# A change to a kernel

A Trainium2 kernel in raw Bass. Each change is traced through the code before it is run; then its result is given, and at the end why.

## The reference

~~~python
import numpy as np
import jax
import jax.numpy as jnp
def _softmax(x, axis=-1):
    return jax.nn.softmax(x, axis=axis)
def _gelu(x):
    return jax.nn.gelu(x, approximate=True)
def _silu(x):
    return jax.nn.silu(x)
def _sigmoid(x):
    return jax.nn.sigmoid(x)
def _layernorm(x, axis=-1, eps=1e-05):
    m = jnp.mean(x, axis=axis, keepdims=True)
    v = jnp.var(x, axis=axis, keepdims=True)
    return (x - m) / jnp.sqrt(v + eps)
def _scatter_add(tgt, idx, src, axis=0):
    return tgt.at[idx].add(src)
def _segment_sum(src, seg, n):
    return jax.ops.segment_sum(src, seg, n)
kernel_name = 'mk_adaln_ffn_d1_seqx_r2_fff9f0'
def setup_inputs(seed: int=0):
    np.random.seed(seed)
    _w = jnp.asarray
    def _rec_inputs():
        import jax
        import jax.numpy as jnp
        _rk = jax.random.key(seed)
        x = -0.0003929 + 0.9999 * jax.random.normal(jax.random.fold_in(_rk, 1), (4, 1024, 512), jnp.float32)
        _lenS = 1024 - jax.random.randint(jax.random.fold_in(_rk, 7), (4,), 0, max(1, 1024 // 4) + 1, jnp.int32)
        _lenS2 = 1024 - jax.random.randint(jax.random.fold_in(_rk, 8), (4,), 0, max(1, 1024 // 4) + 1, jnp.int32)
        cond_256 = -0.0209273 + 1.04763 * jax.random.normal(jax.random.fold_in(_rk, 11), (4, 128), jnp.float32)
        return (x, cond_256)
    x, cond_256 = _rec_inputs()
    def _L0_cond_setup():
        import jax, jax.numpy as jnp
        import numpy as np
        EPS = 1e-08
        def hamilton(q1, q2):
            w1, x1, y1, z1 = (q1[..., i, :] for i in range(4))
            w2, x2, y2, z2 = (q2[..., i, :] for i in range(4))
            w = w1 * w2 - x1 * x2 - y1 * y2 - z1 * z2
            x = w1 * x2 + x1 * w2 + y1 * z2 - z1 * y2
            y = w1 * y2 - x1 * z2 + y1 * w2 + z1 * x2
            z = w1 * z2 + x1 * y2 - y1 * x2 + z1 * w2
            return jnp.stack([w, x, y, z], axis=-2)
        def _normalize(q):
            return q / jnp.sqrt(jnp.sum(q * q, axis=0, keepdims=True) + EPS)
        key = jax.random.key(seed)
        k1, k2, k3, k4 = jax.random.split(key, 4)
        B, T, d_model = (4, 2048, 512)
        quat_dim = d_model // 4
        x = jax.random.normal(k1, (B, T, d_model), dtype=jnp.float32)
        q_left = jax.random.normal(k2, (4, quat_dim), dtype=jnp.float32)
        q_right = jax.random.normal(k3, (4, quat_dim), dtype=jnp.float32)
        spectral_gate = jax.random.uniform(k4, (1, 1, 1, quat_dim), dtype=jnp.float32)
        return {'x': x, 'q_left': q_left, 'q_right': q_right, 'spectral_gate': spectral_gate}
    _L0_cond_all = _L0_cond_setup()
    _L0_cond_in = {k: v for k, v in _L0_cond_all.items() if k in ('q_right', 'spectral_gate')}
    del _L0_cond_all
    def _L0_ffn_setup():
        import jax, jax.numpy as jnp
        import numpy as np
        E = 8
        K = 2
        D = 512
        H = 2048
        CAP_FACTOR = 1.0
        key = jax.random.key(seed)
        ks = jax.random.split(key, 5)
        x = jax.random.normal(ks[0], (4, 1024, D), jnp.float32)
        gate_w = jax.random.normal(ks[1], (E, D), jnp.float32) * 0.02
        fc1_w = jax.random.normal(ks[2], (E, H, D), jnp.float32) * 0.02
        fc1_b = jnp.zeros((E, 1, H), jnp.float32)
        fc2_w = jax.random.normal(ks[3], (E, H, D), jnp.float32) * 0.02
        fc2_b = jnp.zeros((E, 1, D), jnp.float32)
        return {'x': x, 'gate_w': gate_w, 'fc1_w': fc1_w, 'fc1_b': fc1_b, 'fc2_w': fc2_w, 'fc2_b': fc2_b}
    _L0_ffn_all = _L0_ffn_setup()
    _L0_ffn_in = {k: v for k, v in _L0_ffn_all.items() if k in ('gate_w', 'fc1_w', 'fc1_b', 'fc2_w', 'fc2_b')}
    del _L0_ffn_all
    return {'x': x, 'cond_256': cond_256, 'L0_cond_q_right': _L0_cond_in['q_right'], 'L0_cond_spectral_gate': _L0_cond_in['spectral_gate'], 'L0_ffn_gate_w': _L0_ffn_in['gate_w'], 'L0_ffn_fc1_w': _L0_ffn_in['fc1_w'], 'L0_ffn_fc1_b': _L0_ffn_in['fc1_b'], 'L0_ffn_fc2_w': _L0_ffn_in['fc2_w'], 'L0_ffn_fc2_b': _L0_ffn_in['fc2_b']}
def reference(x, cond_256, L0_cond_q_right, L0_cond_spectral_gate, L0_ffn_gate_w, L0_ffn_fc1_w, L0_ffn_fc1_b, L0_ffn_fc2_w, L0_ffn_fc2_b):
    import jax
    import jax.numpy as jnp
    def _L0_cond_ref(x, q_left, q_right, spectral_gate):
        import jax, jax.numpy as jnp
        import numpy as np
        EPS = 1e-08
        def hamilton(q1, q2):
            w1, x1, y1, z1 = (q1[..., i, :] for i in range(4))
            w2, x2, y2, z2 = (q2[..., i, :] for i in range(4))
            w = w1 * w2 - x1 * x2 - y1 * y2 - z1 * z2
            x = w1 * x2 + x1 * w2 + y1 * z2 - z1 * y2
            y = w1 * y2 - x1 * z2 + y1 * w2 + z1 * x2
            z = w1 * z2 + x1 * y2 - y1 * x2 + z1 * w2
            return jnp.stack([w, x, y, z], axis=-2)
        def _normalize(q):
            return q / jnp.sqrt(jnp.sum(q * q, axis=0, keepdims=True) + EPS)
        B, T, d_model = x.shape
        quat_dim = d_model // 4
        x_quat = x.reshape(B, T, 4, quat_dim)
        x_spectral = jnp.fft.fft(x_quat, axis=1)
        x_filtered = jnp.fft.ifft(x_spectral * spectral_gate, axis=1).real.astype(x.dtype)
        q_left_n = _normalize(q_left)
        q_right_n = _normalize(q_right)
        conj_sign = jnp.array([1.0, -1.0, -1.0, -1.0], dtype=x.dtype)[:, None]
        q_right_conj = q_right_n * conj_sign
        x_right = hamilton(x_filtered, q_right_conj)
        x_rotated = hamilton(q_left_n, x_right)
        return x_rotated.reshape(B, T, d_model)
    def _L0_ffn_ref(x, gate_w, fc1_w, fc1_b, fc2_w, fc2_b):
        import jax, jax.numpy as jnp
        import numpy as np
        E = 8
        K = 2
        D = 512
        H = 2048
        CAP_FACTOR = 1.0
        B, S, Dm = x.shape
        xf = x.reshape(-1, Dm)
        N = xf.shape[0]
        cap = int(K * CAP_FACTOR * ((N + E - 1) // E))
        logits = xf @ gate_w.T
        scores = jax.nn.softmax(logits, axis=-1)
        topv, topi = jax.lax.top_k(scores, K)
        gates = topv / jnp.sum(topv, axis=-1, keepdims=True)
        offset = jnp.zeros((E,), jnp.int32)
        locs = []
        for j in range(K):
            mask = jax.nn.one_hot(topi[:, j], E, dtype=jnp.int32)
            loc_in = jnp.cumsum(mask, axis=0) - 1 + offset[None, :]
            locs.append(jnp.take_along_axis(loc_in, topi[:, j:j + 1], axis=1)[:, 0])
            offset = offset + mask.sum(axis=0)
        loc = jnp.stack(locs, axis=1)
        valid = loc < cap
        flat_idx = jnp.where(valid, topi * cap + loc, 0)
        w = valid.astype(xf.dtype)
        disp = jnp.zeros((E * cap, Dm), xf.dtype)
        disp = disp.at[flat_idx.reshape(-1)].add((xf[:, None, :] * w[:, :, None]).reshape(-1, Dm))
        de = disp.reshape(E, cap, Dm)
        h = jax.nn.relu(jnp.einsum('ecd,ehd->ech', de, fc1_w) + fc1_b)
        eo = jnp.einsum('ech,ehd->ecd', h, fc2_w) + fc2_b
        gathered = eo.reshape(E * cap, Dm)[flat_idx]
        out = jnp.sum(gathered * (gates * w)[:, :, None], axis=1)
        return out.reshape(B, S, Dm)
    x = x + _L0_ffn_ref(_L0_cond_ref(x, cond_256, L0_cond_q_right, L0_cond_spectral_gate), L0_ffn_gate_w, L0_ffn_fc1_w, L0_ffn_fc1_b, L0_ffn_fc2_w, L0_ffn_fc2_b)
    return x
_drawn_inputs = setup_inputs
def setup_inputs(seed=0):
    import zlib
    import numpy as np
    out = dict(_drawn_inputs(seed))
    spreads = {'L0_ffn_fc1_b': (0.0, 0.1), 'L0_ffn_fc2_b': (0.0, 0.1)}
    factors = {}
    for name, (base, spread) in spreads.items():
        noise = np.random.default_rng([zlib.crc32(name.encode()), seed]).standard_normal(out[name].shape)
        drawn = base * np.exp(spread * noise) if base else spread * noise
        out[name] = jnp.asarray(drawn.astype(out[name].dtype))
    for name, factor in factors.items():
        out[name] = (out[name] * factor).astype(out[name].dtype)
    return out
~~~

## The kernel

This version passes the check below. Parts that the changes do not touch are left out, as marked.

~~~python
from contextlib import ExitStack
import concourse.bass as bass
from concourse import mybir
F32 = mybir.dt.float32
F32R = mybir.dt.float32r
I32 = mybir.dt.int32
BF16 = mybir.dt.bfloat16
ACT = mybir.ActivationFunctionType
ALU = mybir.AluOpType
X = mybir.AxisListType.X
ds = bass.ds
P = 128
def program(nc, x, cond, q_right, spectral, gate_w, fc1_w, fc1_b, fc2_w, fc2_b, out):
    B, S, D = x.shape
    E, H, _ = fc1_w.shape
    TOKENS = B * S
    TOPK = 2
    CAP = TOPK * (TOKENS // E)
    Q = D // P
    TJ = TOKENS // P
    HT = H // P
    SLAB = 512
    SB = SLAB // P
    BLOCKS = E * CAP // P
    GROUPS = HT // 2
    STEPS = 2 * HT
    UNIT = SLAB // 2
    XC = 4
    CHUNKS = TJ // XC
    XBUF = 4
    LAG = 3
    UNITS = CHUNKS * Q
    JH = TJ // 2
    BLK = 32
    W1_DMAS = P // BLK
# ... lines 36 to 42 stand in the diff
    NEXT_ORDER = (B11, T1, T2, B21, T3, T4, B22)
    BANK_C11, BANK_P5 = 1, 2
    EO = (4, 0)
# ... lines 46 to 57 left out
    table_dram = nc.dram_tensor("table_dram", [E * CAP, RECORD], F32, kind="Internal").ap()
    ctx = ExitStack()
    with ctx:
        def sb(name, shape, dt=F32, where=ctx):
            return where.enter_context(nc.sbuf_tensor(name, shape, dt))
        def sem(name):
            return ctx.enter_context(nc.semaphore(name))
# ... lines 65 to 68 left out
        scatter_row = sb("scatter_row", [P, BLOCKS], I32)
        records = sb("records", [P, TOPK * TJ * 2 + RECORD])
        slot_row = sb("slot_row", [P, TOPK * TJ], I32)
        table = sb("table", [P, BLOCKS, 2])
# ... lines 73 to 77 left out
        early = ExitStack()
# ... lines 79 to 81 left out
        token1 = sb("token1", [P, BLOCKS], where=early)
# ... lines 83 to 86 left out
        tot = sb("tot", [P, TOPK * E], where=early)
# ... lines 88 to 96 left out
        before = sb("before", [P, P], where=early)
# ... lines 98 to 127 left out
        rot_terms = sb("rot_terms", [P, Q, Q, Q], where=early)
        gwT = sb("gwT", [P, Q, E], where=early)
        grot = sb("grot", [P, Q, E], where=early)
# ... lines 131 to 137 stand in the diff
        yc_lo = sb("yc_lo", [P, 7, 2, SLAB], F32R)
        w2_hi = sb("w2_hi", [P, 3, D], F32R)
        w2_lo = sb("w2_lo", [P, 3, D], F32R)
        h1 = sb("h1", [P, HT, SLAB])
        yfull = sb("yfull", [P, Q, 2 * SLAB])
        h_hi = sb("h_hi", [P, 3, SLAB], F32R)
        h_lo = sb("h_lo", [P, 3, SLAB], F32R)
# ... lines 145 to 155 left out
        ps = ctx.enter_context(nc.psum_tensor("ps", [P, 8, SLAB], F32))
        eo = ps[:, 0:Q, :]
        hp = ps[:, 4:6, :]
        wp_all = ps[:, 6, :]
        xp_all = ps[:, 7, :]
# ... lines 161 to 166 stand in the diff
        b1_ps = wp_all[:, P:P + E * HT]
        small_in, gw_in, b1_in = sem("small_in"), sem("gw_in"), sem("b1_in")
        x_in0 = [sem(f"x_in0_{q}") for q in range(Q)]
        x_in = [x_in0] + [[sem(f"x_in{c}_{n}") for n in range(2 if c == 1 else 1)] for c in range(1, CHUNKS)]
# ... lines 171 to 178 left out
        logitsT_kept, logits_T = sem("logitsT_kept"), sem("logits_T")
        part_ready = sem("part_ready")
# ... lines 181 to 187 stand in the diff
        tables_ready, signs_ready = sem("tables_ready"), sem("signs_ready")
        dve_chain = sem("dve_chain")
        w1_T, w1_sums, w1_hi_ready, w1_ready = sem("w1_T"), sem("w1_sums"), sem("w1_hi_ready"), sem("w1_ready")
        w2_hi_ready, w2_ready = sem("w2_hi_ready"), sem("w2_ready")
# ... lines 192 to 203 left out
        h_hi_ready, h_ready = sem("h_hi_ready"), sem("h_ready")
        bits_set, eo_seeded = sem("bits_set"), sem("eo_seeded")
        fc2_step, eo_done = sem("fc2_step"), sem("eo_done")
# ... lines 207 to 212 left out
        def version(N):
            e, n = N // STEPS, N % STEPS
            return e * VERSIONS + (n if n < HT else n - KEPT)
# ... lines 216 to 218 left out
        def load_cut(eng, to, rows_128, arrived):
            cut = rows_128.rearrange("(hq r) (k dq c) -> dq r k hq c", r=BLK, k=Q, c=BLK)
            for dq in range(W1_DMAS):
                part = to[dq * BLK:(dq + 1) * BLK, :].rearrange("r (k hq c) -> r k hq c", k=Q, c=BLK)
                eng.dma_start(part, cut[dq]).then_inc(arrived, 16)
        def await_step(eng, N):
            if N % HT == HT - 1:
                eng.wait_ge(eo_done, SB * (N // HT + 1))
# ... lines 227 to 230 left out
        def _(sp):
# ... lines 232 to 237 left out
            for n in range(2):
                half = slice(n * D // 2, (n + 1) * D // 2)
                sp.dma_start(x_all[:, XC:2 * XC, half], x_tiles[:, XC:2 * XC, half]).then_inc(x_in[1][n], 16)
            for c in range(2, CHUNKS):
                tiles = slice(XC * c, XC * (c + 1))
                sp.dma_start(x_all[:, tiles, :], x_tiles[:, tiles, :]).then_inc(x_in[c][0], 16)
# ... lines 244 to 250 left out
            def load_w2(v):
                if v >= 3:
                    sp.wait_ge(w2_ready, v - 2)
# ... lines 254 to 256 left out
            def cut_x(V):
                sp.wait_ge(cut_out[V % 2], 16 * (V // 2 + 1))
                for bb in range(2):
                    load_cut(sp, x_blk[:, V % 2 * 2 + bb, :], slots_dram[V % 2, bb], cut_in[V % 2])
# ... lines 261 to 263 left out
            for c in range(CHUNKS):
                tiles = slice(XC * c, XC * (c + 1))
                for arrived in x_in[c]:
                    sp.wait_ge(arrived, 16)
# ... lines 268 to 272 left out
            cut_x(1)
            for e in range(E):
                last = e == E - 1
                for g in range(GROUPS):
                    G, N = e * GROUPS + g, e * STEPS + 2 * g
                    if e and not last and g == 2:
                        cut_x(4 * e + 3)
                    if e and e < E - 2 and g == 5:
                        cut_x(4 * e + 4)
                    if e and e < E - 2 and g == 6:
# ... lines 283 to 294 stand in the diff
                    N = e * STEPS + HT + tile
                    if tile >= KEPT and version(N) + 3 < E * VERSIONS:
                        load_w2(version(N) + 3)
                    if e == 0 and tile == 6:
                        cut_x(4)
                    if e == 0 and tile == 11:
                        cut_x(5)
                    if e and e < E - 2 and tile == 11:
                        cut_x(4 * e + 6)
        @block.gpsimd
        def _(pool):
            chain = [0]
            def link(ins):
                chain[0] += 1
                ins.then_inc(pool_chain, 1)
                pool.wait_ge(pool_chain, chain[0])
            link(pool.memset(ident[:, :], 0.0))
            pool.affine_select(out=ident[:, :], in_=ident[:, :], compare_op=ALU.not_equal, fill=1.0, base=0,
                               pattern=[[-1, P]], channel_multiplier=1).then_inc(consts_ready, 1)
            link(pool.memset(sign[:, :, :, :], 1.0))
            NEGATIVE = (((0, 1), (0, 2), (0, 3), (1, 2), (2, 3), (3, 1)), ((1, 0), (1, 2), (2, 0), (2, 3), (3, 0), (3, 1)))
            for a in range(2):
                for i, j in NEGATIVE[a]:
                    ins = pool.memset(sign[:, a, i, j:j + 1], -1.0)
            ins.then_inc(signs_ready, 1)
            pool.iota(part_i[:, :], pattern=[[0, 1]], base=0, channel_multiplier=TJ)
            pool.iota(j1[:, :], pattern=[[1, TJ]], base=1, channel_multiplier=0, allow_small_or_imprecise_dtypes=True)
# ... lines 322 to 340 stand in the diff
            pool.wait_ge(exps_ready, 1)
            link(pool.tensor_tensor(ex_sums[:, :, 0:4], ex[:, :, 0:4], ex[:, :, 4:8], ALU.add))
            link(pool.tensor_tensor(ex_sums[:, :, 4:6], ex_sums[:, :, 0:2], ex_sums[:, :, 2:4], ALU.add))
            pool.wait_ge(counts_ready, 1)
            pool.tensor_tensor(gate_parts[:, 0, :], v2, mx, ALU.subtract).then_inc(shifted, 1)
            link(pool.tensor_tensor(gate_parts[:, 2, :], ex_sums[:, :, 4], ex_sums[:, :, 5], ALU.add))
            pool.tensor_scalar(gate_parts[:, 2, :], gate_parts[:, 2, :], 1.0, None, ALU.add).then_inc(sums_made, 1)
# ... lines 348 to 352 left out
            pool.indirect_dma_start(
                rows[:, SB - 1, :], None, x_rows,
                bass.IndirectOffsetOnAxis(ap=part_i[:, 0:1], axis=0)).then_inc(idle_in, 16)
            pool.wait_ge(idle_in, 16)
# ... lines 357 to 375 left out
            def finish_records():
# ... lines 377 to 393 left out
                for k in range(TOPK):
                    ins = pool.tensor_tensor(record_parts[:, k, :, 1], gate_parts[:, 3 + k, :], gate_parts[:, 5, :], ALU.mult)
                ins.then_inc(records_ready, 1)
                pool.wait_ge(records_ready, 1)
            def scatter_records(columns):
                for c in columns:
                    pool.indirect_dma_start(
                        table_dram, bass.IndirectOffsetOnAxis(ap=slot_row[:, c:c + 1], axis=0),
                        records[:, 2 * c:2 * c + RECORD], None, bounds_check=E * CAP - 1, oob_is_err=False).then_inc(records_out, 16)
# ... lines 403 to 408 left out
            def scatter_rows(s):
                for b in range(SB):
                    at = SB * s + b
                    pool.wait_ge(sums_ready, at + 1)
                    pool.indirect_dma_start(
                        out_rows, bass.IndirectOffsetOnAxis(ap=scatter_row[:, at:at + 1], axis=0),
                        slab_rows[s % 2][:, b, :], None, bounds_check=TOKENS - 1, oob_is_err=False).then_inc(rows_out, 16)
                pool.wait_ge(rows_out, 16 * SB * (s + 1))
            def load_b2(e):
                if e:
# ... lines 419 to 425 stand in the diff
            store_x(0)
            load_b2(0)
# ... lines 428 to 439 left out
            pool.wait_ge(records_out, 16 * TOPK * TJ)
            for e in range(E):
                pool.dma_start(table[:, NB * e:NB * (e + 1), :],
                               table_dram[CAP * e:CAP * (e + 1), 0:2].rearrange("(p n) a -> p n a", n=NB)).then_inc(table_in, 16)
# ... lines 444 to 446 left out
            for e in range(E):
# ... lines 448 to 458 left out
                pool.wait_ge(h_ready, e * STEPS + HT + SB)
# ... lines 460 to 466 left out
        def _(act):
# ... lines 468 to 493 left out
            for k in range(2 * Q):
                ins = act.activation(diag[:, k, :], ident[:, :], ACT.Copy, scale=rot[:, k // Q, k % Q:k % Q + 1])
# ... lines 496 to 517 left out
            def y_high(e, slot, made, src):
                act.wait_ge(rotated, rotated_by(e, 1, 3 if e else 6))
                if made:
                    act.wait_ge(yt_done, 4 * e + made)
                if e:
                    act.wait_ge(p3_done, GROUPS * e)
                act.activation(yc_hi[:, slot, :, :], src, ACT.Copy).then_inc(yc_hi_ready, 1)
            y11, y12 = yfull[:, 0:2, 0:SLAB], yfull[:, 0:2, SLAB:2 * SLAB]
            y21, y22 = yfull[:, 2:4, 0:SLAB], yfull[:, 2:4, SLAB:2 * SLAB]
# ... lines 527 to 536 left out
            def seed_c11(G):
                e, g = G // GROUPS, G % GROUPS
                act.wait_ge(p1_done, G + 1)
                if g:
                    act.wait_ge(h_ready, e * STEPS + 2 * g - 1)
# ... lines 542 to 548 left out
            def keep_c11(N):
# ... lines 550 to 552 left out
                act.activation(h_hi[:, N % 3, :], ps[:, BANK_C11, :], ACT.Relu).then_inc(h_hi_ready, 1)
# ... lines 554 to 557 left out
            act.wait_ge(out_init, 16 * CHUNKS)
# ... lines 559 to 572 left out
            act.activation(yc_hi[:, B21, :, :], y21, ACT.Copy).then_inc(yc_hi_ready, 1)
            seed_c11(0)
            y_high(0, T2, 2, y11)
            y_high(0, T1, 1, t1)
            y_high(0, T3, 3, y12)
            act.wait_ge(records_ready, 1)
            for e in range(E):
                last = e == E - 1
                for g in range(GROUPS):
                    G, N = e * GROUPS + g, e * STEPS + 2 * g
# ... lines 583 to 595 stand in the diff
                    if last:
                        slab = None
                    if G:
                        w2_high(N)
                    if slab is not None:
                        first_of_slab(e + 1, slab, (0, 1))
                    act.wait_ge(p7_done, G + 1)
                    if G:
                        act.wait_ge(h_ready, N - (HT if g == 0 else 0))
# ... lines 605 to 615 left out
                    else:
                        act.wait_ge(c21_kept, G)
                        seed_eo(2 * e + 1, 0)
                        act.wait_ge(h_ready, N + 1)
# ... lines 620 to 627 left out
                    act.activation(h_hi[:, (N + 1) % 3, :], running(G), ACT.Relu, bias=odd_bias).then_inc(h_hi_ready, 1)
# ... lines 629 to 666 left out
        def _(dve):
            chain = [0]
            def link(ins):
                chain[0] += 1
                ins.then_inc(dve_chain, 1)
                dve.wait_ge(dve_chain, chain[0])
# ... lines 673 to 751 left out
            for k, (v, w, from_) in enumerate(((mx, w1m, lg[:, :, :]), (v2, w2m, score[:, :, :]))):
# ... lines 753 to 758 left out
                if k == 0:
                    dve.scalar_tensor_tensor(score[:, :, :], hot_k, -1e30, lg[:, :, :], ALU.mult, ALU.add).then_inc(masked, 1)
# ... lines 761 to 765 left out
            dve.tensor_copy(tot[:, :], cnt[:, :, TJ - 1]).then_inc(counts_ready, 1)
# ... lines 767 to 782 left out
            def block_table(k):
                hot_b, hot_t, hot_q = tables01[k]
                numbers = value[:, 1:NB + 1, :].unsqueeze(1).to_broadcast([P, TJ // 2, NB, 2])
                dve.tensor_tensor(hot_t[:, :, :, :], numbers, of_pairs(n_f[:, k, :], TJ // 2, NB), ALU.is_equal).then_inc(hot_t_ready, 1)
                dve.wait_ge(hot_t_ready, k + 1)
                dve.tensor_tensor(hot_q[:, :, 0, :, :], hot_t[:, :, :, :], of_pairs(j1[:, :], TJ // 2, NB), ALU.mult)
            def row_table(k, part, parts):
                hot_b, hot_t, hot_q = tables01[k]
                m = TJ // 2 // parts
                pairs = slice(part * m, (part + 1) * m)
                numbers = value[:, :, :].unsqueeze(1).to_broadcast([P, m, P, 2])
                dve.tensor_tensor(hot_b[:, pairs, :, :], numbers, of_pairs(p_f[:, k, 2 * part * m:2 * (part + 1) * m], m, P),
                                  ALU.is_equal).then_inc(hots_ready, 1)
            def make_scores():
                e2, sm, s1, s2_, both = (gate_parts[:, n, :] for n in range(1, 6))
                dve.wait_ge(sums_made, 1)
                dve.wait_ge(exps_ready, 2)
                link(dve.reciprocal(s1, sm))
# ... lines 801 to 810 stand in the diff
                row_table(0, part, 4)
            block_table(1)
# ... lines 813 to 820 left out
            def w2_low(N):
                v = version(N)
                dve.wait_ge(w2_hi_ready, v + 1)
                dve.tensor_tensor(w2_lo[:, v % 3, :], w2_raw[:, v % 3, :], w2_hi[:, v % 3, :].bitcast(F32), ALU.subtract
                                  ).then_inc(w2_ready, 1)
            y11, y12 = yfull[:, 0:2, 0:SLAB], yfull[:, 0:2, SLAB:2 * SLAB]
            y21, y22 = yfull[:, 2:4, 0:SLAB], yfull[:, 2:4, SLAB:2 * SLAB]
            def y_sum(e, n):
# ... lines 829 to 833 left out
                if n == 1:
                    dve.wait_ge(yt_done, 4 * e + 1)
                    dve.wait_ge(yc_ready, y_ready(e, B11))
                    dve.tensor_tensor(y11, y22, t1, ALU.subtract).then_inc(yt_done, 1)
                if n == 2:
                    dve.wait_ge(yt_done, 4 * e + 1)
                    dve.tensor_tensor(y12, y22, y12 if e else ps[:, 4:6, :], ALU.subtract).then_inc(yt_done, 1)
                if n == 3:
                    dve.wait_ge(yt_done, 4 * e + 2)
                    dve.wait_ge(yc_ready, y_ready(e, B21))
                    dve.tensor_tensor(y21, y21, y11, ALU.subtract).then_inc(yt_done, 1)
# ... lines 845 to 860 left out
            def rotate(e, t, j):
# ... lines 862 to 864 left out
                for i in range(Q):
                    y = yfull[:, i, t * SLAB:(t + 1) * SLAB].rearrange("p (b n) -> p b n", b=SB)
                    ins = dve.scalar_tensor_tensor(y, x_turned[:, :, j, :], rot[:, i, j:j + 1], y, ALU.mult, ALU.add)
                ins.then_inc(rotated, 1)
            def rotate_ps(u):
                for n, j in enumerate((2, 3, 1)):
                    if n:
                        dve.wait_ge(rotated, 3 * u + n)
                    for i in range(Q):
# ... lines 874 to 876 left out
                        ins = dve.scalar_tensor_tensor(y, xth[:, 4 * u + j, :], rot[:, i, j:j + 1], y, ALU.mult, ALU.add)
                    ins.then_inc(rotated, 1)
            def rotate_half(u):
                dve.wait_ge(x_kept, u - 1)
                for n, j in enumerate((1, 2, 3)):
                    if n:
                        dve.wait_ge(rotated, 3 * u + n)
                    for i in (2, 3):
# ... lines 885 to 887 left out
                        ins = dve.scalar_tensor_tensor(y, x_upper[:, u - 2, j, :], rot[:, i, j:j + 1], y, ALU.mult, ALU.add)
                    ins.then_inc(rotated, 1)
            def low_of(N, full):
                dve.wait_ge(h_hi_ready, N + 1)
                dve.scalar_tensor_tensor(h_lo[:, N % 3, :], full, 0.0, h_hi[:, N % 3, :].bitcast(F32), ALU.max, ALU.subtract
                                         ).then_inc(h_ready, 1)
            def read_table():
                after = slice(2 * NB, BLOCKS)
# ... lines 896 to 901 stand in the diff
                                         ).then_inc(tables_ready, 1)
            def add_rows(s, blocks):
                dve.wait_ge(rows_in, 16 * SB * (s + 1))
                for b in blocks:
                    at = SB * s + b
                    to = slab_rows[s % 2][:, b, :]
                    dve.wait_ge(eo_done, at + 1)
                    dve.scalar_tensor_tensor(to, ps[:, EO[s % 2] + b, :], table[:, at, 1:2], to, ALU.mult, ALU.add
# ... lines 910 to 933 left out
            def keep_c22(G, bias):
                dve.wait_ge(p5_done, G + 1)
                dve.wait_ge(s3_ready, G + 1)
                dve.scalar_tensor_tensor(h1[:, 2 * (G % GROUPS) + 1, :], ps[:, BANK_P5, :], bias, s3[:, :],
                                         ALU.add, ALU.add).then_inc(c22_done, 1)
            def keep_c12(G, bias):
                dve.wait_ge(p3_done, G + 1)
                dve.wait_ge(s2_ready, G + 1)
                dve.scalar_tensor_tensor(h1[:, 2 * (G % GROUPS), :], ps[:, BANK_P5, :], bias, s2[:, :],
                                         ALU.add, ALU.add).then_inc(c12_done, 1)
            def low_of_c21(N):
                dve.wait_ge(h_hi_ready, N + 1)
                dve.wait_ge(c21_kept, N // STEPS * GROUPS + N % STEPS // 2 + 1)
                dve.tensor_tensor(h_lo[:, N % 3, :], s3[:, :], h_hi[:, N % 3, :].bitcast(F32), ALU.subtract
                                  ).then_inc(h_ready, 1)
# ... lines 949 to 1044 left out
        def _(pe):
# ... lines 1046 to 1049 left out
            for q in range(Q):
                ins = pe.transpose(gw_ps[:, q * E:(q + 1) * E], gw_nat[:, q * P:(q + 1) * P], ident[0:E, 0:E])
            ins.then_inc(small_T, 1)
# ... lines 1053 to 1064 left out
            def turn_logits(g):
                pe.wait_ge(logitsT_kept, g + 1)
                for t in range(XC):
                    at = (g * XC + t) * 2 * E
                    ins = pe.transpose(xp_all[:, at:at + 2 * E], logitsT[:, g % 2, t * P:(t + 1) * P],
                                       ident[0:2 * E, 0:2 * E])
                ins.then_inc(logits_T, 1)
            for u in range(UNITS + LAG):
                if u < UNITS:
                    if u < Q:
                        pe.wait_ge(x_in0[u], 16)
                    elif u % Q == 0:
                        pe.wait_ge(x_in[u // Q][0], 16)
                    elif u == Q + Q // 2:
                        pe.wait_ge(x_in[1][1], 16)
                    for t in range(XC):
                        ins = pe.transpose(eo[:, u % Q, t * P:(t + 1) * P],
                                           x_all[:, (u // Q) * XC + t, (u % Q) * P:(u % Q + 1) * P], ident[:, :])
                    ins.then_inc(xT_ps, 1)
# ... lines 1084 to 1091 left out
            turn_logits(CHUNKS - 1)
            pe.wait_ge(b1_in, 16)
            pe.transpose(b1_ps, b1_nat[:, :], ident[:, :]).then_inc(b1_T, 1)
            pe.wait_ge(consts_ready, 3)
# ... lines 1096 to 1101 stand in the diff
                for part in range(parts):
                    pe.wait_ge(hots_ready, before_k + part + 1)
                    for j in range(part * TJ // parts, (part + 1) * TJ // parts):
                        ins = pe.matmul(token_ps[k], hot_b[:, j // 2, :, j % 2], hot_q[:, j // 2, :, :, j % 2],
                                        start=(j == 0), stop=(j == TJ - 1))
                ins.then_inc(hots_used, 1)
# ... lines 1108 to 1115 left out
            for b in range(2 * SB):
# ... lines 1117 to 1121 left out
                for j in range(Q):
                    ins = pe.transpose(xth[:, 4 * (b // 2) + j, b % 2 * P:(b % 2 + 1) * P], x0_rows[:, b, j * P:(j + 1) * P], ident[:, :])
                ins.then_inc(x_T, 1)
            pe.wait_ge(diag_ready, 1)
            for u in range(2):
                pe.wait_ge(x_kept, u + 1)
                for i in range(2):
                    for j in range(Q):
                        ins = pe.matmul(ps[:, 4 + i, u * UNIT:(u + 1) * UNIT], diag[:, Q * i + j, :], x_upper[:, u, j, :],
                                        start=(j == 0), stop=(j == Q - 1), skip_group_check=True)
                ins.then_inc(y12_done, 1)
            def product(o, y, par, bank, first, last, done):
                for q in range(2):
                    rows_ = slice(q * P, (q + 1) * P)
                    hi, lo = w1c_hi[:, par, o, rows_], w1c_lo[:, par, o, rows_]
                    pe.matmul(bank, hi, yc_hi[:, y, q, :], start=first and q == 0, stop=False, skip_group_check=True)
# ... lines 1138 to 1144 stand in the diff
                pe.wait_ge(h_hi_ready, N + 1)
                pe.wait_ge(w2_hi_ready, v + 1)
                if tile == HT - 1:
                    pe.wait_ge(h_ready, N + 1)
                    pe.wait_ge(w2_ready, v + 1)
                    for b in range(SB):
                        blk = slice(b * P, (b + 1) * P)
                        pe.matmul(eo_s[:, b, :], h_hi[:, c, blk], w2_hi[:, w, :], start=False, stop=False, skip_group_check=True)
                        pe.matmul(eo_s[:, b, :], h_hi[:, c, blk], w2_lo[:, w, :], start=False, stop=False, skip_group_check=True)
                        ins = pe.matmul(eo_s[:, b, :], h_lo[:, c, blk], w2_hi[:, w, :], start=False, stop=True, skip_group_check=True)
                        ins.then_inc(eo_done, 1)
                    return
                for b in range(SB):
                    blk = slice(b * P, (b + 1) * P)
                    if tile == 0:
                        pe.wait_ge(eo_seeded, SB * s + b + 1)
                    pe.matmul(eo_s[:, b, :], h_hi[:, c, blk], w2_hi[:, w, :], start=False, stop=False, skip_group_check=True)
                pe.wait_ge(h_ready, N + 1)
# ... lines 1163 to 1168 stand in the diff
                    ins = pe.matmul(eo_s[:, b, :], h_hi[:, c, blk], w2_lo[:, w, :], start=False, stop=False, skip_group_check=True)
# ... lines 1170 to 1187 stand in the diff
                ins.then_inc(bits_set, 1)
            def keep_warm(count):
                for n in range(count):
                    pe.matmul(ps[:, BANK_P5, :], w1c_hi[:, 0, A11, 0:P], yc_hi[:, B11, 0, :], start=True, stop=True)
            def p1(G):
                e, g = G // GROUPS, G % GROUPS
                if g == 0:
                    pe.wait_ge(yc_ready, y_ready(e, B11))
                if G <= 1:
                    pe.wait_ge(w1a_ready, G + 1)
                else:
                    pe.wait_ge(w1_ready, G + 1)
                if g >= 2:
                    pe.wait_ge(c21_kept, G - 1)
                elif e:
                    pe.wait_ge(sums_ready, SB * (2 * e - 1) + 3 * g + 1)
                if G == 0:
                    set_bits((BANK_C11,))
                product(A11, B11, G % 2, ps[:, 3 * (G % 2), :], True, False, p1_done)
# ... lines 1207 to 1220 left out
            for e in range(E):
                p1(e * GROUPS)
                p1(e * GROUPS + 1)
                for g in range(GROUPS):
# ... lines 1225 to 1251 left out
                    if g < GROUPS - 1 and g and G > 1:
                        p1(G + 1)
                    if g == 0:
                        pe.wait_ge(yc_ready, y_ready(e, T4))
                    pe.wait_ge(s3_ready, G + 1)
                    product(A22, T4, par, bank, False, True, p4_done)
                    if g == 0:
                        pe.wait_ge(yc_ready, y_ready(e, B22))
# ... lines 1260 to 1268 stand in the diff
_INS = ['x', 'cond_256', 'L0_cond_q_right', 'L0_cond_spectral_gate', 'L0_ffn_gate_w', 'L0_ffn_fc1_w',
        'L0_ffn_fc1_b', 'L0_ffn_fc2_w', 'L0_ffn_fc2_b']
# ... lines 1271 to 1286 left out
~~~

## The check

Each version is built for the chip and then run in the instruction-level simulator with its race detector on. The run must end, and the outputs must be finite and agree with the reference within bounds. A version can fail by a data race, a semaphore race, a deadlock, NaN or inf, wrong values, a read of memory that it has not written, or a refusal by the build. The simulator fills memory that was never written with NaN and refuses most reads of bytes that still belong to an earlier tile.

## Change 1, to the kernel above

~~~diff
--- before.py
+++ after.py
@@ -36,7 +36,7 @@
     SKIP = 2 * TOKENS
     NB = BLOCKS // E
     NOWHERE = 1 << 20
-    RECORD = 16
+    RECORD = 128
     A22, A11, A12, S1, S2, S3, S4 = range(7)
     B11, B21, T2, T3, T1, T4, B22 = range(7)
     FIRST_ORDER = (B11, B21, T2, T1, T3, T4, B22)
@@ -131,7 +131,7 @@
         grot_terms = sb("grot_terms", [P, Q, E, Q], where=early)
         grot_hl = sb("grot_hl", [P, Q, 2 * E], F32R, where=early)
         ones = sb("ones", [P, P], where=early)
-        zeros = sb("zeros", [P, E * CAP * RECORD // P], where=early)
+        slot_number = sb("slot_number", [P, NB], where=early)
         early.close()
         record_parts = records[:, 0:TOPK * TJ * 2].rearrange("p (k j a) -> p k j a", k=TOPK, a=2)
         yc_hi = sb("yc_hi", [P, 7, 2, SLAB], F32R)
@@ -161,6 +161,7 @@
         xth = ps[:, :, :].rearrange("p a (b n) -> p (a b) n", b=2)
         logits_hl = xp_all.rearrange("p (j a e) -> p j a e", a=2, e=E)
         ahead_ps = hp[:, 0, 0:TOPK * E]
+        filled_ps = hp[:, 1, 0:E]
         token_ps = [bank[:, 256:256 + 2 * NB].rearrange("p (a n) -> p a n", a=2) for bank in (hp[:, 1, :], wp_all)]
         small_ps = wp_all[:, 0:9]
         gw_ps = wp_all[:, 16:16 + Q * E]
@@ -181,7 +182,7 @@
         masked, shifted, exps_ready = sem("masked"), sem("shifted"), sem("exps_ready")
         sums_made, scores_ready = sem("sums_made"), sem("scores_ready")
         counts_ready, ahead_ready, ahead_kept = sem("counts_ready"), sem("ahead_ready"), sem("ahead_kept")
-        table_cleared, idle_in = sem("table_cleared"), sem("idle_in")
+        idle_in = sem("idle_in")
         records_ready, records_out, table_in = sem("records_ready"), sem("records_out"), sem("table_in")
         hot_t_ready, hots_p_ready = sem("hot_t_ready"), sem("hots_p_ready")
         hots_ready, hots_used, slots_ready = sem("hots_ready"), sem("hots_used"), sem("slots_ready")
@@ -283,12 +284,12 @@
                         cut_x(4 * e + 5)
                     load_w2(version(N) + 3)
                     load_w2(version(N) + 4)
+                    if G == 4:
+                        cut_x(3)
                     if G + 3 < E * GROUPS:
                         load_w1(G + 3)
                     if G == 3:
                         cut_x(2)
-                    if G == 4:
-                        cut_x(3)
                     if G == GROUPS + 1:
                         cut_x(6)
                 for tile in range(HT):
@@ -322,19 +323,16 @@
             pool.iota(first_i[:, :], pattern=[[-1, E]], base=E, channel_multiplier=0)
             pool.iota(value[:, :, :], pattern=[[1, P], [0, 2]], base=0, channel_multiplier=0,
                       allow_small_or_imprecise_dtypes=True).then_inc(consts_ready, 1)
-            pool.iota(record_parts[:, :, :, 0], pattern=[[0, TOPK], [1, TJ]], base=1,
-                      channel_multiplier=TJ, allow_small_or_imprecise_dtypes=True)
+            pool.iota(record_parts[:, :, :, 0].bitcast(I32), pattern=[[0, TOPK], [1, TJ]], base=1, channel_multiplier=TJ)
+            pool.iota(slot_number[:, :], pattern=[[1, NB]], base=0, channel_multiplier=NB,
+                      allow_small_or_imprecise_dtypes=True)
             pool.memset(records[:, TOPK * TJ * 2:], 0.0)
-            link(pool.memset(zeros[:, :], 0.0))
             link(pool.memset(ones[:, :], 1.0))
             link(pool.memset(carry[:, :, :], 1.0))
             pool.memset(carry[:, :, 0:1], 0.0)
             pool.affine_select(out=before[:, :], in_=ones[:, :], compare_op=ALU.is_gt, fill=0.0, base=0,
                                pattern=[[1, P]], channel_multiplier=-1).then_inc(consts_ready, 1)
             mx, v2 = st[:, 0, :], st[:, 3, :]
-            for arrived in x_in[CHUNKS - 1]:
-                pool.wait_ge(arrived, 16)
-            pool.dma_start(table_dram.rearrange("(p k) a -> p (k a)", p=P), zeros[:, :]).then_inc(table_cleared, 16)
             pool.wait_ge(masked, 1)
             pool.tensor_tensor(dl[:, :, :], score[:, :, :], mx.unsqueeze(2).to_broadcast([P, TJ, E]), ALU.subtract
                                ).then_inc(shifted, 1)
@@ -419,7 +417,6 @@
                     pool.wait_ge(eo_seeded, 2 * SB * e)
                 pool.dma_start(b2_bc[:, :], b2_rows[e:e + 1, :].partition_broadcast(P)).then_inc(b2_in, 16)
             pool.wait_ge(out_init, 16 * CHUNKS)
-            pool.wait_ge(table_cleared, 16)
             pool.wait_ge(slots_ready, 2)
             gather_x(0)
             finish_records()
@@ -583,13 +580,13 @@
                     odd_bias = b1T[:, e * HT + 2 * g + 1:e * HT + 2 * g + 2]
                     if e and g == 0:
                         seed_c11(G)
+                    if G == 0:
+                        y_high(0, T4, 4, y21)
+                        y_high(0, B22, 0, y22)
                     act.wait_ge(p6_done, G + 1)
                     if G:
                         act.wait_ge(c12_done, G)
                     act.activation(s2[:, :], running(G), ACT.Copy).then_inc(s2_ready, 1)
-                    if G == 0:
-                        y_high(0, T4, 4, y21)
-                        y_high(0, B22, 0, y22)
                     if G:
                         keep_c11(N)
                     slab = {1 if e else 2: 0, 5 if e else 6: 1}.get(g)
@@ -801,10 +798,15 @@
                 link(dve.tensor_tensor(s2_, e2, s1, ALU.mult))
                 link(dve.tensor_tensor(both, s1, s2_, ALU.add))
                 dve.reciprocal(both, both).then_inc(scores_ready, 1)
+            filled = scatter_row[:, :].bitcast(F32)
             def read_slots(k):
                 rows_k = slice(NB * k, NB * (k + 1))
                 dve.wait_ge(hots_used, k + 1)
-                link(dve.tensor_reduce(token1[:, rows_k], token_ps[k].rearrange("p a n -> p n a"), X, ALU.add))
+                tokens = dve.tensor_reduce(token1[:, rows_k], token_ps[k].rearrange("p a n -> p n a"), X, ALU.add)
+                if k == 0:
+                    dve.tensor_tensor(filled.rearrange("p (e n) -> p e n", e=E), filled_ps.unsqueeze(2).to_broadcast([P, E, NB]),
+                                      slot_number[:, :].unsqueeze(1).to_broadcast([P, E, NB]), ALU.is_gt)
+                link(tokens)
                 dve.tensor_scalar(gather_row[:, rows_k], token1[:, rows_k], -1.0, 0.0, ALU.add, ALU.max).then_inc(slots_ready, 1)
             block_table(0)
             for part in range(4):
@@ -896,6 +898,7 @@
                 empty = slot_row[:, :].bitcast(F32)
                 dve.wait_ge(table_in, 16 * E)
                 dve.wait_ge(slots_ready, 2)
+                link(dve.tensor_tensor(table[:, :, 0], table[:, :, :].bitcast(I32)[:, :, 0], filled, ALU.mult))
                 link(dve.tensor_scalar(empty, table[:, :, 0], 0.0, float(SKIP), ALU.is_equal, ALU.mult))
                 dve.tensor_scalar(gather_row[:, after], table[:, after, 0], -1.0, 0.0, ALU.add, ALU.max)
                 dve.scalar_tensor_tensor(scatter_row[:, :], table[:, :, 0], -1.0, empty, ALU.add, ALU.add
@@ -1096,6 +1099,8 @@
             pe.wait_ge(counts_ready, 1)
             pe.matmul(ahead_ps, before[:, :], tot[:, :], start=True, stop=False)
             pe.matmul(ahead_ps[:, E:2 * E], ones[:, :], tot[:, 0:E], start=False, stop=True).then_inc(ahead_ready, 1)
+            for k in range(TOPK):
+                pe.matmul(filled_ps, ones[:, :], tot[:, k * E:(k + 1) * E], start=k == 0, stop=k == TOPK - 1)
             def find_tokens(k, parts, before_k):
                 hot_b, hot_q = ((hot_b0, hot_q0), (hot_b1, hot_q1))[k]
                 pe.wait_ge(hots_p_ready, k + 1)
@@ -1138,7 +1143,7 @@
                     pe.matmul(bank, hi, yc_lo[:, y, q, :], start=False, stop=False, skip_group_check=True)
                     ins = pe.matmul(bank, lo, yc_hi[:, y, q, :], start=False, stop=last and q == 1, skip_group_check=True)
                 ins.then_inc(done, 1)
-            def fc2(N):
+            def fc2(N, between=None):
                 s, tile, c, v = N // HT, N % HT, N % 3, version(N)
                 w = v % 3
                 eo_s = ps[:, EO[s % 2]:EO[s % 2] + SB, :]
@@ -1163,6 +1168,8 @@
                 for b in range(SB):
                     blk = slice(b * P, (b + 1) * P)
                     pe.matmul(eo_s[:, b, :], h_lo[:, c, blk], w2_hi[:, w, :], start=False, stop=False, skip_group_check=True)
+                if between is not None:
+                    p1(between)
                 pe.wait_ge(w2_ready, v + 1)
                 for b in range(SB):
                     blk = slice(b * P, (b + 1) * P)
@@ -1170,18 +1177,26 @@
                 ins.then_inc(fc2_step, 1)
             def fc2_end(N):
                 eo_s = ps[:, EO[1]:EO[1] + SB, :]
-                for b in range(SB):
-                    blk = slice(b * P, (b + 1) * P)
-                    for n in range(N, N + 3):
-                        c, w = n % 3, version(n) % 3
-                        if b == 0:
-                            pe.wait_ge(w2_ready, version(n) + 1)
-                            pe.wait_ge(h_ready, n + 1)
-                        pe.matmul(eo_s[:, b, :], h_hi[:, c, blk], w2_hi[:, w, :], start=False, stop=False, skip_group_check=True)
-                        pe.matmul(eo_s[:, b, :], h_hi[:, c, blk], w2_lo[:, w, :], start=False, stop=False, skip_group_check=True)
-                        ins = pe.matmul(eo_s[:, b, :], h_lo[:, c, blk], w2_hi[:, w, :], start=False, stop=n == N + 2,
-                                        skip_group_check=True)
-                    ins.then_inc(eo_done, 1)
+                def add_step(n, b):
+                    c, w, blk = n % 3, version(n) % 3, slice(b * P, (b + 1) * P)
+                    pe.matmul(eo_s[:, b, :], h_hi[:, c, blk], w2_hi[:, w, :], start=False, stop=False, skip_group_check=True)
+                    pe.matmul(eo_s[:, b, :], h_hi[:, c, blk], w2_lo[:, w, :], start=False, stop=False, skip_group_check=True)
+                    return pe.matmul(eo_s[:, b, :], h_lo[:, c, blk], w2_hi[:, w, :], start=False, stop=n == N + 2,
+                                     skip_group_check=True)
+                for n in (N, N + 1):
+                    pe.wait_ge(w2_ready, version(n) + 1)
+                    pe.wait_ge(h_ready, n + 1)
+                    add_step(n, 0)
+                for n in (N, N + 1):
+                    add_step(n, 1)
+                pe.wait_ge(w2_ready, version(N + 2) + 1)
+                pe.wait_ge(h_ready, N + 3)
+                for b in range(2):
+                    add_step(N + 2, b).then_inc(eo_done, 1)
+                for b in range(2, SB):
+                    add_step(N, b)
+                    add_step(N + 1, b)
+                    add_step(N + 2, b).then_inc(eo_done, 1)
             def set_bits(banks):
                 for bank in banks:
                     ins = pe.matmul(ps[:, bank, :], w1c_hi[:, 0, A11, 0:P], yc_hi[:, B11, 0, :], start=True, stop=True)
@@ -1260,9 +1275,7 @@
                     pe.wait_ge(c22_done, G + 1)
                     product(S4, B22, par, ps[:, BANK_P5, :], False, True, p3_done)
                     if g:
-                        fc2(N - 1)
-                    if G == 1:
-                        p1(G + 1)
+                        fc2(N - 1, 2 if G == 1 else None)
                 for n in range(HT - 2, STEPS if e < E - 1 else STEPS - 3):
                     fc2(e * STEPS + n)
             fc2_end(E * STEPS - 3)
~~~

### Trace

1. Hunks, in order.
- `RECORD` 16 to 128: `records`, `table_dram`, the scatter width.
- `zeros` out, `slot_number` [P, 8] in.
- `filled_ps`: bank 5, columns 0:8.
- `table_cleared` out.
- SP: `cut_x(3)` before `load_w1(7)`.
- Pool: token iota in int32, `slot_number` iota, clear and its waits out.
- ACT: two `y_high` calls before `p6_done` at G = 0.
- DVE: `filled` in `scatter_row`, masking in `read_table`.
- PE: two count matmuls, `p1(2)` inside `fc2(1)`, `fc2_end` regrouped.

2. Sizes. TOKENS = 4096, TJ = 32, E = 8, CAP = 1024, BLOCKS = 64, NB = 8. `records` has 128 + 128 = 256 columns. The last scatter, c = 63, takes `records[:, 126:254]`, and `records[:, TOPK * TJ * 2:]` is set to 0.0, so each record is written throughout. The width grows by 448 bytes per partition, while `zeros` loses 4096 - 32 bytes inside `early`. The full SBUF total is not printed.

3. Does the int32 token survive? The iota writes 1..4096 as int32 bits; fp32-to-fp32 DMA moves bits. `table[:, :, :].bitcast(I32)[:, :, 0]` has 4-byte elements at a stride of 8 bytes, and VectorE converts integers to fp32, exact below 2^24. The output overlays the input element for element. Both inputs start at partition 0, so quadrants agree.

4. Is `slot_number` written before DVE reads it? Pool issues it before the `affine_select` that makes `consts_ready` reach 3. Each Q7 is FIFO, and an instruction completes only when all eight cores are done. PE has `pe.wait_ge(consts_ready, 3)`, then `hots_used`, which DVE waits on. The order reaches DVE.

5. Bank 5 accumulation. `filled_ps` starts at k = 0 and adds at k = 1; `token_ps[0]` later starts in the same bank at columns 256:272. That start clears bits, not data, and the count group is already closed. `ahead_ps` is bank 4, so its reader does not meet these writes. PE completes matmuls in order, hence `hots_used` = 1 covers the counts.

6. Is the count right? `tot` is per-partition, k-major. Multiplying by `ones` puts the sum over partitions of both choices on every partition. Slots run from 0 with the second choice after the first, so slot p*8+n is filled exactly when count > p*8+n. `slot_number` has multiplier NB and step 1, matching `"(p n) a -> p n a"`. The mask agrees with the layout.

7. Is `filled` kept? It lies in `scatter_row`, which has its own storage outside `early`. The new masking multiply is linked before `scatter_row` is overwritten. On DVE, `filled` is followed by the `tensor_scalar` that increments `slots_ready`; strict FIFO and the wait on `slots_ready` in `read_table` cover the read. `link(tokens)` still waits for the reduction before `token1` is used. The only PSUM input is `filled_ps`.

8. Last read of early bytes. `ones` and `tot` are now read after the `ahead_ready` increment. Whether a later buffer over them is gated only by `ahead_ready` depends on omitted lines. `find_tokens` follows these matmuls on PE, and no printed line makes this a fault.

9. Removed waits. The last `x_in` wait protected nothing but the clear's timing; `masked` follows. The `table_cleared` wait ordered zeroing before scatters. With zeroing gone no ordering is missing, but the initial contents of `table_dram` are: it is "Internal" and now written only by `scatter_records`.

10. Which rows stay unwritten? Total assignments are 8192, equal to E*CAP. Any routing imbalance makes some expert exceed 1024 and another fall short; a random gate makes exact balance practically impossible. Still, `table_in` copies columns 0:2 of every row. Short experts' tail rows thus bring never-written words, NaN in this simulator, into both `table[:, :, 0]` and `table[:, :, 1]`.

11. Column 0: NaN bits read as int32 are a finite integer, times 0 gives 0. `empty` becomes SKIP = 8192, `scatter_row` 8191, above TOKENS-1 = 4095, so the row is skipped. The gather index clamps to 0.

12. Column 1 has no mask. `add_rows` runs `ps * table[:, at, 1:2] + to` for all partitions. On a short expert the scalar is NaN, so the row in `slab_rows` becomes NaN. Formerly the cleared gate was 0 and the row finite. The NaN rows are then skipped by `bounds_check=TOKENS - 1`, so `out` itself stays clean. Yet the NaN does arise on the way, out of unwritten memory.

13. `fc2_end`: for b = 0 and 1, steps N and N+1 precede N+2; b = 2 and 3 take all three. The waits for each step precede its first use on the same queue, `stop` falls on N+2, and `eo_done` rises four times in block order. Sums and counts hold.

14. `p1(2)` within `fc2(1)`: it writes bank 0, while slab 0 of `fc2` uses banks 4 to 7. It waits `c21_kept` 1 and `w1_ready` 3. Whether `w1_ready` 3 depends on `fc2_step` 2 lies in omitted lines; slot reuse of `h_hi` asks for step 2 only at N = 4, so no cycle shows.

15. ACT: `y_high(0, T4, 4, y21)` needs `yt_done` 4 before `s2_ready` 1 can be given. A cycle would arise if DVE placed `keep_c12(0)` before that sum; the DVE order is omitted. For SP, `cut_x(3)` waits `cut_out[1]` at 32 before `load_w1(7)`; Pool's gate for that store is omitted as well. Neither can be carried to a failure.

16. Weighing: the moved waits and count matmuls show no fault. The certain finding is the unmasked gate column: unwritten DRAM enters `table` and `add_rows` computes NaN from it. The skipped scatter keeps it out of `out`, so a test looking only at outputs would pass; one that also looks at intermediate values stops there. The forecast is NaN on the way, with a pass as the close alternative.

Verdict before the run: it produces NaN or inf (chance of passing: 45 in 100).

### Result

The version produced NaN or inf.

~~~text
NonfiniteError: table_dram has 4 nan elements, 0.1953125%
~~~

## Trying a fix

Steps 9 and 10 found it: the message's 4 of 2048 elements are two unfilled rows in one expert's 1024-by-2 `table_in` read. The read itself stops, before step 12's `add_rows`. Repair: zeros in columns 0:2 before scattering, taken from the zero tail of `records`.

~~~diff
--- before.py
+++ after.py
@@ -183,5 +183,5 @@
         sums_made, scores_ready = sem("sums_made"), sem("scores_ready")
         counts_ready, ahead_ready, ahead_kept = sem("counts_ready"), sem("ahead_ready"), sem("ahead_kept")
-        idle_in = sem("idle_in")
+        table_cleared, idle_in = sem("table_cleared"), sem("idle_in")
         records_ready, records_out, table_in = sem("records_ready"), sem("records_out"), sem("table_in")
         hot_t_ready, hots_p_ready = sem("hot_t_ready"), sem("hots_p_ready")
@@ -327,5 +327,5 @@
             pool.iota(slot_number[:, :], pattern=[[1, NB]], base=0, channel_multiplier=NB,
                       allow_small_or_imprecise_dtypes=True)
-            pool.memset(records[:, TOPK * TJ * 2:], 0.0)
+            link(pool.memset(records[:, TOPK * TJ * 2:], 0.0))
             link(pool.memset(ones[:, :], 1.0))
             link(pool.memset(carry[:, :, :], 1.0))
@@ -334,4 +334,8 @@
                                pattern=[[1, P]], channel_multiplier=-1).then_inc(consts_ready, 1)
             mx, v2 = st[:, 0, :], st[:, 3, :]
+            no_records = records[:, TOPK * TJ * 2:TOPK * TJ * 2 + 2 * NB].rearrange("p (n a) -> p n a", a=2)
+            for e in range(E):
+                pool.dma_start(table_dram[CAP * e:CAP * (e + 1), 0:2].rearrange("(p n) a -> p n a", n=NB),
+                               no_records).then_inc(table_cleared, 16)
             pool.wait_ge(masked, 1)
             pool.tensor_tensor(dl[:, :, :], score[:, :, :], mx.unsqueeze(2).to_broadcast([P, TJ, E]), ALU.subtract
@@ -418,4 +422,5 @@
                 pool.dma_start(b2_bc[:, :], b2_rows[e:e + 1, :].partition_broadcast(P)).then_inc(b2_in, 16)
             pool.wait_ge(out_init, 16 * CHUNKS)
+            pool.wait_ge(table_cleared, 16 * E)
             pool.wait_ge(slots_ready, 2)
             gather_x(0)
~~~

Eight small DMAs cover all 8192 rows in exactly the columns read later, and the wait for 128 orders them before every record scatter. The linked memset covers their source. No SBUF is added. An empty row then has token 0 and gate 0. The remaining risks are a semaphore limit and the moved ACT or SP waits, whose counterparts are not printed and which the NaN may have hidden; a pass is likely. Chance of passing: 82 in 100.

The patched version passed the check.

The run confirms that eight zero writes to columns 0:2, waited for at 128, cure the unwritten read; a chip was not tried. The row index of an unfilled slot was already 8191 without these writes, so for the outputs on a chip the patch, by the printed lines, only quiets the check. "before every record scatter" rests on calls in left-out lines. Given up is part of the clear's removal: 2 of 128 columns are cleared again, so the count mask is spare, though its int32 conversion is needed. The linked memset may be spare too, as a linked one follows; it was not tested alone.

## Why change 1 failed

The rule is that each DRAM word a load takes must have been written before that load. It comes from the check's NaN fill. Before the change, the zero write to the whole of `table_dram` and `pool.wait_ge(table_cleared, 16)` protected the load.

On a chip the printed lines point to the checker alone objecting: an int32 read as a number times 0 gives 0, the row gets index 8191, and `bounds_check=TOKENS - 1` skips it, whatever its gate. This was not run.

The trace in hindsight. Step 10 decided it: the "tail rows thus bring never-written words".

Step 16 is false where "`add_rows` computes NaN from it" and the test "stops there". The message names `table_dram`. `read_table` waits for `table_in` at 16 × 8 = 128, so the stop likely comes at the load, before `add_rows`. Step 12's NaN rows were not run.

Steps 8, 14 and 15 leaned on left-out lines. The count matmuls and mask of steps 4 to 8, the `fc2_end` of step 13 and the moves in 14 and 15 all stay in the patched version, so the simulator's pass clears them there. For the mask it shows only that filled rows keep their token: an unfilled row now holds 0 whatever the mask does. No second fault showed.

To carry over. When a change removes the clear of a DRAM table that is filled by a scatter, check whether the later load still covers rows that the scatter may leave unwritten. A mask applied after that load does not stop the checker from refusing it.
